# A change to a kernel

A Trainium2 kernel in raw Bass. Each change is traced through the code before it is run; then its result is given, and at the end why.

## The inputs

The reference program's inputs, by name, type and shape:

~~~text
x: float32 [4, 256, 256]
ctx_2048: float32 [4, 1601, 256]
mask_BxSx4224_bf0: bool [4, 256, 528]
L0_attn_w_qkv: float32 [768, 256]
L0_attn_w_out: float32 [256, 256]
L0_xattn_wq: float32 [256, 256]
L0_xattn_wk: float32 [256, 256]
L0_xattn_wv: float32 [256, 256]
L0_xattn_wo: float32 [256, 256]
L0_ffn_w_gate: float32 [1024, 256]
L0_ffn_w_up: float32 [1024, 256]
L0_ffn_w_down: float32 [256, 1024]
L1_attn_Wq: float32 [256, 2048]
L1_attn_Wkvc: float32 [256, 64]
L1_attn_Wkdec: float32 [64, 512]
L1_attn_Wvdec: float32 [64, 512]
L1_attn_Wqrope: float32 [256, 1024]
L1_attn_Wkrope: float32 [64, 256]
L1_attn_Wo: float32 [3072, 256]
L1_xattn_Wq: float32 [256, 256]
L1_xattn_Wg: float32 [256, 256]
L1_xattn_bg: float32 [256]
L1_xattn_Wkv: float32 [512, 256]
L1_xattn_Wo: float32 [256, 256]
L1_ffn_w_gate: float32 [256, 8]
L1_ffn_w1: float32 [8, 256, 512]
L1_ffn_w3: float32 [8, 256, 512]
L1_ffn_w2: float32 [8, 512, 256]
~~~

## The kernel

This version passes the check below. Parts that the changes do not touch are left out, as marked.

~~~python
import numpy as np
import concourse.bass as bass
from concourse import mybir
from contextlib import ExitStack
F32 = mybir.dt.float32
F32R = mybir.dt.float32r
BF16 = mybir.dt.bfloat16
U32 = mybir.dt.uint32
I32 = mybir.dt.int32
ACT = mybir.ActivationFunctionType
ALU = mybir.AluOpType
AX = mybir.AxisListType.X
P = 128
B, S, E = 4, 256, 256
KT = E // P
TPB = S // P
NT = B * TPB
LN_EPS = 1e-5
H0, D0, WIN = 16, 16, 64
D0P = 32
QUADS = P // D0P
GROUPS = KT * TPB
H0F = H0 // KT
CTX = 1601
CB = -(-CTX // P)
CLAST = CTX - (CB - 1) * P
CP = -(-CB // 2)
KEYS = CTX + S
CCOLS = [(0, 512), (512, 1024), (1024, KEYS - 511), (KEYS - 512, CTX)]
TCOLS = CCOLS[:3] + [(KEYS - 511, CTX)]
SCOLS = CCOLS[:2] + [(1024, KEYS - 512), (KEYS - 512, KEYS)]
RBLOCKS = [(0, 4), (4, 8), (8, CB)]
RSTEPS = (0, 1, 3)
NR = len(RBLOCKS) + 1
FF = 1024
QMAX = 127.0
Q_EPS = 1e-5
MAGIC = 1.5 * 2.0 ** 23
H1, KV1, HD, RD, LAT = 16, 4, 128, 64, 64
RH = RD // 2
SC1 = float(HD + RD) ** -0.5
PAIRS = H1 // 2
Z_EPS = 1e-6
DX = 16
HT = P // DX
NE, TOPK, FI = 8, 2, 512
CAP = 30.0
FM = FI // P
TOKENS = B * S
TILES = TOKENS * TOPK // P + NE - 1
ROWS = NE * TOKENS + (TILES - TOKENS * TOPK // P) * P
EXP_W = 2 * KT * FI + FM * E
ROW_W = E + 2
C_ID, C_WMASK, C_PAR, C_BLK, C_HM, C_TRI, C_COS, C_SIN, C_THR, C_EROW, C_TILE, C_TOK, C_N = (
    int(n) for n in np.cumsum([0, P, 2 * P, 2, P, 8, NE * NE, H1, H1, NE, NE, TILES, TOPK * NT]))
NEG = -1e30
LO, HI = 0, 1
KBANKS = (4, 5, 0, 1)
GATE_BANKS, QUERY_BANKS = (2, 7, 7, 7), (0, 1, 1, 1)
def constants():
    c = np.zeros((P, C_N), np.float32)
    c[:, C_ID:C_ID + P] = np.eye(P)
    q, k = np.arange(P)[:, None], np.arange(P)[None, :]
    d0 = q - k
    k1 = np.where(q < WIN, (k + WIN) % (2 * WIN), k)
    d1 = (q % WIN) + WIN - k1
    c[:, C_WMASK:C_WMASK + P] = np.where((d0 >= 0) & (d0 <= WIN), 0, NEG)
    c[:, C_WMASK + P:C_WMASK + 2 * P] = np.where((d1 >= 0) & (d1 <= WIN), 0, NEG)
    c[:, C_PAR:C_PAR + 2] = (q // D0) % 2 == np.arange(2)[None, :]
    c[:, C_BLK:C_BLK + P] = (q // D0) == (k // D0)
    c[:, C_HM:C_HM + 8] = (np.arange(P)[:, None] // D0) == np.arange(8)[None, :]
    c[:, C_TRI:C_TRI + NE * NE] = (np.arange(NE)[None, :] < np.arange(NE)[:, None]).reshape(1, -1)
    c[:, C_THR:C_THR + NE] = P * ROW_W * np.arange(NE)
    c[:, C_EROW:C_EROW + NE] = TOKENS * ROW_W * np.arange(NE)
    c[:, C_TILE:C_TILE + TILES] = np.arange(TILES)
    c[:, C_TOK:C_TOK + NT] = 1 + P * np.arange(NT)[None, :] + np.arange(P)[:, None]
    c[:, C_TOK + NT:C_TOK + 2 * NT] = TOKENS
    freqs = (1.0 / np.float32(10000.0) ** (np.arange(0, RD, 2, dtype=np.float32) / np.float32(RD))).astype(np.float32)
    ang = np.outer(np.arange(H1, dtype=np.float32), freqs).astype(np.float32)
    cos, sin = np.cos(ang.astype(np.float64)), np.sin(ang.astype(np.float64))
    g = np.arange(H1) // (H1 // KV1)
    turn = np.tile((cos[g] * cos + sin[g] * sin).T, (P // RH, 1))
    lean = np.tile((sin[g] * cos - cos[g] * sin).T, (P // RH, 1))
    c[:, C_COS:C_COS + H1] = turn
    c[:, C_SIN:C_SIN + H1] = np.where(np.arange(P)[:, None] % RD < RH, -lean, lean)
    return c
def causal_bias():
    d = np.where(np.arange(P)[:, None] >= np.arange(P)[None, :], 0, NEG)
    return np.concatenate([d, np.zeros((P, P)), d], 1).astype(np.float32)
def build(nc, d, xs, ys, out):
    with ExitStack() as ctx:
        def sb(name, shape, dt=F32):
            return ctx.enter_context(nc.sbuf_tensor(name, shape, dt))
        def same_place(**sizes):
            with ExitStack() as names:
                return [names.enter_context(nc.sbuf_tensor(name, [P, n], F32R)) for name, n in sizes.items()]
        def sem(name):
            return ctx.enter_context(nc.semaphore(name))
        class Region:
            def __init__(self, base, words):
                self.base, self.words = base, words
                self.at = 0
            def start(self, at=0):
                self.at = at
            def cut(self, *shape, dt=F32):
                n = int(np.prod(shape))
                words = -(-n // 2) if dt == BF16 else n
                assert self.at + words <= self.words, (self.at, words, self.words)
                v = arena[:, self.base + self.at:self.base + self.at + words]
                self.at += words
                if dt != F32:
                    v = v.bitcast(dt)
                names = " ".join("abcd"[:len(shape)])
                if len(shape) == 1:
                    return v
                return v.rearrange(f"p ({names}) -> p {names}", **dict(zip("abcd", shape)))
        PS_S = ctx.enter_context(nc.psum_tensor("banks03", [P, 4, 512], F32))
        PS_T = ctx.enter_context(nc.psum_tensor("banks45", [P, 2, 512], F32))
        PS = [PS_S[:, n, :] for n in range(4)] + [PS_T[:, n, :] for n in range(2)]
        PS += [ctx.enter_context(nc.psum_tensor(f"bank{n}", [P, 512], F32)) for n in (6, 7)]
        cst = sb("cst", [P, C_N])
        ident = cst[:, C_ID:C_ID + P]
        blk = cst[:, C_BLK:C_BLK + P]
        hmask = cst[:, C_HM:C_HM + 8]
        parity = cst[:, C_PAR:C_PAR + 2]
        tri = cst[:, C_TRI:C_TRI + NE * NE].rearrange("p (a b) -> p a b", a=NE)
        ident16 = sb("ident16", [P, P], BF16)
        cbias = sb("cbias", [P, 3 * P], BF16)
        ones = sb("ones", [P, P])
        magic = sb("magic", [P, 1])
        mhalf = sb("mhalf", [P, 1])
        x_ids = sb("x_ids", [P, NT, E + 2])
        x_row = x_ids[:, :, 0:E]
        xT = sb("xT", [P, KT, B * S])
        res = sb("res", [P, 4, E])
        stats = sb("stats", [P, 4, 6])
        mv = sb("mv", [P, 4, 2])
        nmr = sb("nmr", [P, 4])
        rstd = sb("rstd", [P, 4])
        w_qkv = sb("w_qkv", [P, KT, 3 * E])
        w_x0 = sb("w_x0", [P, 4, KT, E])
        w_x1_split, = same_place(w_x1_split=5 * KT * E)
        w_x1 = sb("w_x1", [P, 5, KT, E])
        wk_hi = sb("wk_hi", [P, KT, E], F32R)
        bg = sb("bg", [P, KT])
        kvd = sb("kvd", [P, B, KT, P + HT])
        w_ff = sb("w_ff", [P, 3, 2 * FF], BF16)
        k_lean = w_ff[0:RD, 2, :].bitcast(F32).rearrange("p (h c) -> p h c", h=H1)
        wabs = sb("wabs", [P, 3])
        wsc = sb("wsc", [P, 3])
        wsi = sb("wsi", [P, 3])
        w_kvc = sb("w_kvc", [P, KT, 2 * LAT])
        w_krT = sb("w_krT", [RD, 2, KV1, LAT])
        k_turn = sb("k_turn", [RD, H1, LAT])
        w_kd = sb("w_kd", [P, KV1, LAT])
        w_vd = sb("w_vd", [P, KV1, LAT])
        w_rt = sb("w_rt", [P, KT, NE])
        CT_W, CR_W = KT * CTX, CB * (E + 2)
        SLOT = CT_W + CR_W
        N2, N1, N3 = 3 * 2 * FF, -(-2 * SLOT // 8) * 8, 13312
        U2_split, U1_split, U3_split = same_place(U2_split=N2, U1_split=N1, U3_split=N3)
        arena = sb("arena", [P, N2 + N1 + N3])
        U2, U1, U3 = Region(0, N2), Region(N2, N1), Region(N2 + N1, N3)
        ctxT, ctxR = [None, None], [None, None]
        for n in (LO, HI):
            U1.start(n * SLOT)
            ctxT[n] = U1.cut(KT, CTX)
            ctxR[n] = U1.cut(CB, E + 2)
        U1.start(SLOT + CT_W)
        zeros = U1.cut(E + 2)
        U1.start(0)
        w_qe = U1.cut(KT, H1, LAT)
        w_vo = U1.cut(PAIRS, E)
        w_qT = U1.cut(H1, E)
        w_qrT = U1.cut(H1, E)[0:RD, :, :]
        w_mapT = U1.cut(E)
        U1.start(KT * H1 * LAT + PAIRS * E)
        w_vh = U1.cut(PAIRS, E)
        w_f32 = U2.cut(3, 2 * FF)
        U2.start(0)
        w_oh = U2.cut(H1, E)
        w_qh = U2.cut(KT, H1, LAT)
        qT = U3.cut(2, KT, S)
        kx = U3.cut(2, 2, 2, KT * 2 * WIN)
        sm = U3.cut(4, H0F, P)
        PT = U3.cut(2, H0F, P)
        vpad = U3.cut(2, 3, H0 * D0P)
        w_o0 = U3.cut(KT, E)
        oT = U3.cut(KT, S)
        U3.start(0)
        pair = lambda *shape: [U3.cut(*shape), U3.cut(*shape)]
        xq = pair(KT, S)
        xk = pair(KT, S)
        xv = pair(TPB, E)
        prob = U3.cut(KEYS + 1)[:, 0:KEYS]
        probT = pair(CB + TPB, P)
        ek_at = U3.at
        kf_lo = U3.cut(3, 2 * E)
        kf_at = U3.at
        kf_hi = U3.cut(2, 2 * E)
        xo = U3.cut(E)
        xoT = U3.cut(KT, P)
        fr = U3.cut(E)
        fq = U3.cut(NT, E, dt=BF16)
        U3.start(ek_at)
        m1 = U3.cut(KT, E + 2)
        U3.start(kf_at)
        m1T = U3.cut(KT, E)
        U3.start(2560)
        fqT = U3.cut(2, KT, S, dt=BF16)
        sg = U3.cut(2, 512)
        hh = U3.cut(2, FF)
        hr = U3.cut(FF)
        hq = U3.cut(2, FF, dt=BF16)
        hqT = U3.cut(2, FF // P, P, dt=BF16)
        U3.start(0)
        cT = U3.cut(2, S)
        dx = [U3.cut(2, KT, S), U3.cut(2, KT, S)]
        qe = U3.cut(3, S)
        cR = U3.cut(2, TPB, LAT)
        U3.start(4096)
        dp = U3.cut(6, 3, P)
        dpT = U3.cut(4, 3 * P)
        DO_RING = PAIRS + 2
        doT = pair(DO_RING, S)
        w_all = arena[:, 0:NE * EXP_W].rearrange("p (e w) -> p e w", e=NE)
        late = Region(NE * EXP_W, N2 + N1 + N3 - NE * EXP_W)
        eq = w_qkv[:, :, 0:2 * E]
        qf = w_ff[:, 0, :].bitcast(F32).rearrange("p (s k t) -> p s k t", s=2, k=KT)
        gate = w_x0
        before16, ones16 = w_ff[:, 1, 0:P], w_ff[:, 1, P:2 * P]
        eat = late.cut(2, KT, S)
        eav = late.cut(2, TPB, E)
        router_at = 9984 - (NE * EXP_W - N2 - N1) + B * KT * S
        late.start(0)
        xg = late.cut(2, E + 2)
        xgT = [late.cut(2, KT, P), late.cut(2, KT, P)]
        sa = late.cut(FI)
        hs = late.cut(FI)
        hT = late.cut(FM, P)
        yt = late.cut(2, E)
        mw = [w_x1[:, 0:4, :, :].rearrange("p a k e -> p (a k e)").rearrange("p (n f) -> p n f", n=2), late.cut(2, KT * FI)]
        assert late.at <= router_at
        late.start(router_at)
        rt = late.cut(NT, NE)
        rt2 = late.cut(NT, NE)
        wgt = late.cut(NT, NE)
        slots = late.cut(NT, NE)
        rtop = late.cut(NT)
        rsm = late.cut(NT)
        rsi = late.cut(NT)
        shi = late.cut(NT)
        ssm = late.cut(NT)
        w_lo, w_hi = late.cut(NT), late.cut(NT)
        rcmp = late.cut(TPB, NE, NE)
        rcm2 = late.cut(TPB, NE, NE)
        kept16 = late.cut(NT, NE, dt=BF16)
        rank = late.cut(NT, NE)
        ebase = late.cut(B, NE)
        tok_rows = late.cut(2, NT, dt=U32)
        y_ids = late.cut(2, dt=U32)
        chosen = late.cut(NT, NE)
        etiles = late.cut(NE)
        eends = late.cut(NE)
        eskip = late.cut(NE)
        tcmp = late.cut(TILES, NE)
        tab = late.cut(2, TILES)
        table = late.cut(2, TILES, dt=I32)
        y_lo = arena[:, 0:NT * E].rearrange("p (t e) -> p t e", t=NT)
        y_hi = arena[:, NT * E:2 * NT * E].rearrange("p (t e) -> p t e", t=NT)
        mx = sb("mx", [P, 4, H0F])
        rsum = sb("rsum", [P, 4, H0F])
        rinv = sb("rinv", [P, 4, H0F])
        bmx = sb("bmx", [P, 8])
        bsum = sb("bsum", [P, 8])
        fs = sb("fs", [P, NT, 8])
        fh = sb("fh", [P, 3, 8])
        dmx = sb("dmx", [P, 8, 2])
        dsm = sb("dsm", [P, 8, 2])
        dri = sb("dri", [P, 8, 2])
        eri = sb("eri", [P, TPB, KT * HT])
        names = """ld_x ld_q0 ld_k0 ld_v0 ld_rows ld_x01 ld_ctxT ld_ctxR ld_ffn_lat ld_cbias ld_wqo ld_out
            const_set ln_var ln_rstd ln_done xT_raw xT_done
            a_q a_k a_v a_q_sb a_k_sb a_v_sb a_vmix a_s a_add a_max a_exp a_rinv a_norm
            a_pt a_pt_act a_pt_dve a_o a_o_sb a_y a_y_sb ld_rest
            b_q b_k b_v hi_part lo_part c_Thi c_Tlo c_Rhi c_Rlo wk_split b_s b_max b_exp b_t b_pt_hi b_pt b_o b_o_sb b_ot b_ot_sb b_y
            x_k x_neg x_exp x_kf x_kf_hi x_kf_lo x_m1 x_m1_sb x_m1T x_m1T_sb x_kv x_kvbd
            w_abs w_sum w_scale w_round w_tern
            f_sc f_fac f_round f_q f_qT f_qT_sb f_gu f_sig f_h f_hsc f_hround f_hq f_hqT f_hqT_sb f_y
            d_w d_w_sb d_c d_c_sb d_rot d_q d_q_sb d_s d_max d_exp d_rinv d_norm
            d_t d_t_act d_t_dve d_o d_o_sb d_o_lo d_y
            e_g e_sig e_q e_exp e_qf e_nd e_av e_avT e_at e_y
            ld_zero_exp r_set r_log r_act r_exp r_v r_kept r_count r_rows m_ids r_scat r_table
            m_x0 m_x1 m_xT m_xT_sb m_xT_lo m_w_hi m_w_lo m_g m_u m_silu m_h m_hT m_hT_sb m_y m_y_sb m_st0 m_st1
            y_got01 y_got23 y_got45 y_got67
            dve_step pool_step""".split()
        G = {n: sem(n) for n in names}
        y_got = ("y_got01", "y_got23", "y_got45", "y_got67")
        d_parts = ["x0", "w0", "w1"]
        for p in range(B * PAIRS):
            if p % PAIRS == PAIRS - 2 and p // PAIRS + 1 < B:
                d_parts.append(f"x{p // PAIRS + 1}")
            if p + 2 < PAIRS:
                d_parts.append(f"w{p + 2}")
            if 0 <= p - 3 < PAIRS:
                d_parts.append(f"o{p - 3}")
        def split_of(part):
            return 3 * B + d_parts.index(part) + 1
        def score_bank(h):
            return PS[1 + h % 3]
        def r32(a):
            if a.dtype == F32R:
                return a
            at = a.offset
            if a.tensor.name == w_x1.name:
                t, rows = w_x1_split, 5 * KT * E
            else:
                t, rows = U2_split, N2
                if at >= N2:
                    t, rows, at = U1_split, N1, at - N2
                if at >= N1 and t is U1_split:
                    t, rows, at = U3_split, N3, at - N1
            assert at < rows
            return bass.AP(t, at, [[rows, a.ap[0][1]]] + list(a.ap[1:]))
        xs_words = xs.rearrange("r w -> (r w)").unsqueeze(1)
        block = ctx.enter_context(nc.Block())
        def PS_xT(stage, b):
            return PS[7] if stage == 1 and b > 1 else (PS[6], PS[0], PS[7], PS[6])[stage]
        NG = B * GROUPS
        def on_act(n):
            return n % GROUPS in (1, 2)
        def pt_done(n):
            count = sum(on_act(i) == on_act(n) for i in range(n + 1))
            return G["a_pt_act" if on_act(n) else "a_pt_dve"], count
        @block.sync
        def _(sp):
            def load(dst, src, s):
                sp.dma_start(dst, src).then_inc(G[s], 16)
            load(xT[:, :, 0:S], d["xT"][:, :, 0:S], "ld_x")
            for n, part in enumerate(("ld_q0", "ld_k0", "ld_v0")):
                load(w_qkv[:, :, n * E:(n + 1) * E], d["w_qkv"][:, :, n * E:(n + 1) * E], part)
                if n == 1:
                    load(cst[:, 0:C_BLK], d["cst"][:, 0:C_BLK], "ld_k0")
            load(xT[:, :, S:B * S], d["xT"][:, :, S:B * S], "ld_rest")
            load(w_o0, d["w_o0"], "ld_rest")
            load(x_row[:, :, :], d["x"].rearrange("(t p) e -> p t e", p=P), "ld_rows")
            load(cst[:, C_BLK:C_N], d["cst"][:, C_BLK:C_N], "ld_rows")
            for n in range(4):
                load(w_x0[:, n, :, :], d[f"w_x0_{n}"], "ld_x01")
            def load_ctxT(b):
                load(ctxT[LO], d["ctxT"][b], "ld_ctxT")
            def load_ctxR(b):
                src = d["ctx"][b]
                load(ctxR[LO][:, 0:CB - 1, 0:E], src[0:(CB - 1) * P, :].rearrange("(t p) e -> p t e", p=P), "ld_ctxR")
                load(ctxR[LO][0:CLAST, CB - 1, 0:E], src[(CB - 1) * P:CTX, :], "ld_ctxR")
            load_ctxT(0)
            load_ctxR(0)
            for n in range(5):
                load(w_x1[:, n, :, :], d[f"w_x1_{n}"], "ld_x01")
            load(bg[:, :], d["bg"], "ld_x01")
            for n in range(3):
                load(w_f32[:, n, :], d[f"w_f{n}"], "ld_ffn_lat")
            sp.wait_ge(G["const_set"], 6)
            xs_tiles = xs.rearrange("(t p) e -> p t e", p=P)
            for at in range(0, ROWS // P, NT):
                n = min(NT, ROWS // P - at)
                load(xs_tiles[:, at:at + n, :], zeros.unsqueeze(1).broadcast_to([P, n, E + 2]), "ld_zero_exp")
            load(w_kvc[:, :, :], d["w_kvc"], "ld_ffn_lat")
            load(w_krT[:, :, :, :], d["w_krT"], "ld_ffn_lat")
            load(w_kd[:, :, :], d["w_kd"], "ld_ffn_lat")
            load(w_vd[:, :, :], d["w_vd"], "ld_ffn_lat")
# ... lines 372 to 391 left out
            def load_rows(i, slot):
                row = sp.value_load(table[0:1, 1, bass.ds(i, 1)], min_val=0, max_val=ROWS - P)
                sp.dma_start(xg[:, slot, :], xs[bass.ds(row, P), :]).then_inc(G[f"m_x{slot}"], 16)
            def m_step(i, slot):
                sp.wait_ge(G["m_xT"], i + 1)
                sp.wait_ge(G["m_ids"], i + 1)
                load_rows(i + 2, slot)
            sp.wait_ge(G["r_table"], 2)
# ... lines 400 to 410 left out
            for t in range(0, NT, 2):
                for c, o in enumerate((y_lo, y_hi)):
                    at = 1 + c * TOKENS + t * P
                    load(o[:, t:t + 2, :], ys[at:at + 2 * P, :].rearrange("(t p) e -> p t e", p=P), y_got[t // 2])
            for t in range(NT):
                sp.wait_ge(G["ln_done"], 5 * NT + t + 1)
# ... lines 417 to 419 left out
        def _(pool):
            g = nc.gpsimd
            g.memset(ones[:, :], 1.0).then_inc(G["const_set"], 1)
            g.memset(vpad, 0.0).then_inc(G["const_set"], 1)
            g.memset(magic[:, :], MAGIC).then_inc(G["const_set"], 1)
            g.memset(mhalf[:, :], -0.5).then_inc(G["const_set"], 1)
            pool.wait_ge(G["const_set"], 2)
            g.tensor_scalar(r32(ctxR[LO][:, :, E:E + 2]), ones[:, 0:2 * CB].rearrange("p (t c) -> p t c", t=CB), 0.0, None, ALU.mult).then_inc(G["const_set"], 1)
            g.memset(zeros, 0.0).then_inc(G["const_set"], 1)
            pool.wait_ge(G["ld_k0"], 32)
            g.tensor_copy(ident16[:, :], ident).then_inc(G["const_set"], 1)
            pool.dma_start(cbias[:, :], d["cbias"]).then_inc(G["ld_cbias"], 16)
            steps = [0]
            def rstd_of(n, centre=False):
                s = n % 4
                pool.wait_ge(G["ln_var"], n + 1)
                g.tensor_scalar(rstd[:, s:s + 1], mv[:, s, 1:2], LN_EPS, None, ALU.add).then_inc(G["pool_step"], 1)
                steps[0] += 1
                pool.wait_ge(G["pool_step"], steps[0])
                g.tensor_tensor(rstd[:, s:s + 1], rstd[:, s:s + 1], mhalf[:, :], ALU.pow).then_inc(G["pool_step" if centre else "ln_rstd"], 1)
                if centre:
                    steps[0] += 1
                    pool.wait_ge(G["pool_step"], steps[0])
                    g.tensor_scalar(nmr[:, s:s + 1], mv[:, s, 0:1], rstd[:, s:s + 1], -1.0, ALU.mult, ALU.mult).then_inc(G["ln_rstd"], 1)
            def a_mixed_values(b):
                pool.wait_ge(G["a_v_sb"], b + 1)
                real = lambda w, lo, hi: vpad[lo:hi, b % 2, w, :].rearrange("p (h c d) -> p h c d", c=4, d=D0)[:, :, 0:4:3, :]
                pool.wait_ge(G["a_norm"], GROUPS * b + 1)
                for j, (w, lo, hi) in enumerate(((1, 0, WIN), (0, WIN, P))):
                    g.tensor_copy(real(2, lo, hi), real(w, lo, hi)).then_inc(G["a_vmix"], 1)
                    pool.wait_ge(G["a_vmix"], 2 * b + j + 1)
            for n in range(NG):
                b, i = divmod(n, GROUPS)
                if i == 1:
                    a_mixed_values(b)
                if i == 0 and b > 1:
                    for t in range(TPB):
                        rstd_of(2 * (b - 2) + t)
                if n == NG - 1:
                    for t in range(TPB):
                        rstd_of(2 * (B - 2) + t)
                pool.wait_ge(G["a_rinv"], n + 1)
                g.tensor_tensor(sm[:, n % 4, :, :], sm[:, n % 4, :, :],
                                rinv[:, n % 4, :].unsqueeze(2).broadcast_to([P, H0F, P]), ALU.mult).then_inc(G["a_norm"], 1)
            pool.wait_ge(G["ld_zero_exp"], 16 * (NE + 1))
            g.tensor_scalar(r32(ctxR[HI][:, :, E:E + 2]), ones[:, 0:2 * CB].rearrange("p (t c) -> p t c", t=CB), 1.0, None, ALU.mult).then_inc(G["const_set"], 1)
            pool.wait_ge(G["ld_rows"], 32)
            for c in range(TOPK):
                g.tensor_copy(x_ids[:, :, E + c], cst[:, C_TOK + c * NT:C_TOK + (c + 1) * NT]).then_inc(G["const_set"], 1)
            for t in range(TPB):
                rstd_of(2 * (B - 1) + t)
            each_head = lambda x: x.unsqueeze(1).broadcast_to([RD, H1 // KV1, LAT])
            table_of = lambda at, g1: cst[0:RD, at + g1 * (H1 // KV1):at + (g1 + 1) * (H1 // KV1)].unsqueeze(2).broadcast_to(
                [RD, H1 // KV1, LAT])
            def d_turned():
                pool.wait_ge(G["ld_ffn_lat"], 128)
                for g1 in range(KV1):
                    heads = slice(g1 * (H1 // KV1), (g1 + 1) * (H1 // KV1))
                    g.tensor_tensor(k_turn[:, heads, :], each_head(w_krT[:, 0, g1, :]), table_of(C_COS, g1), ALU.mult).then_inc(G["d_rot"], 1)
                    g.tensor_tensor(k_lean[:, heads, :], each_head(w_krT[:, 1, g1, :]), table_of(C_SIN, g1), ALU.mult).then_inc(G["d_rot"], 1)
                for g1 in range(KV1):
                    heads = slice(g1 * (H1 // KV1), (g1 + 1) * (H1 // KV1))
                    pool.wait_ge(G["d_rot"], 2 * g1 + 2)
                    g.tensor_tensor(k_turn[:, heads, :], k_turn[:, heads, :], k_lean[:, heads, :], ALU.add).then_inc(G["d_rot"], 1)
            for b in range(B):
                if b > 0:
                    rstd_of(NT + 2 * b - 1)
                rstd_of(NT + 2 * b)
                if b == 0:
                    d_turned()
            rstd_of(2 * NT - 1)
            for n in range(NT):
                rstd_of(2 * NT + n, centre=True)
            pool.wait_ge(G["ld_x01"], 160)
            g.tensor_scalar(bg[:, :], bg[:, :], 0.5, None, ALU.mult).then_inc(G["const_set"], 1)
            def norm_p(p):
                for h in (2 * p, 2 * p + 1):
                    pool.wait_ge(G["d_rinv"], h + 1)
                    for j, (a, z) in enumerate(((0, 1), (1, 3))):
                        g.tensor_scalar(dp[:, h % 6, a:z, :], dp[:, h % 6, a:z, :], dri[:, h % 8, j:j + 1], 1.0,
                                        ALU.mult, ALU.mult).then_inc(G["d_norm"], 1)
            for p in range(B * PAIRS + 1):
                b, q = divmod(p, PAIRS)
                if p > 0:
                    norm_p(p - 1)
                if q == 5 and b > 0:
                    for t in range(TPB):
                        rstd_of(3 * NT + 2 * (b - 1) + t)
            def e_rstd(n):
                for t in range(TPB):
                    rstd_of(n + t, centre=True)
            def r_scatter(b):
                pool.wait_ge(G["r_rows"], 2 * b + 2)
                pool.wait_ge(G["ln_done"], 4 * NT + 2 * b + 2)
                if b == 0:
                    pool.wait_ge(G["const_set"], 10)
                for t in range(2 * b, 2 * b + 2):
                    for c in range(TOPK):
                        z = E + 1 + c
                        g.indirect_dma_start(xs_words, bass.IndirectOffsetOnAxis(ap=tok_rows[:, c, t:t + 1], axis=0),
                                             x_ids[:, t, 0:z], None).then_inc(G["r_scat"], 16)
            e_rstd(4 * NT - 2)
            e_rstd(4 * NT)
            e_rstd(4 * NT + 2)
            r_scatter(0)
            e_rstd(4 * NT + 4)
            r_scatter(1)
            e_rstd(4 * NT + 6)
            r_scatter(2)
            r_scatter(3)
            def m_ids(i):
                slot = i % 2
                pool.wait_ge(G[f"m_x{slot}"], 16 * (i // 2 + 1))
                if i >= 2:
                    pool.wait_ge(G[f"m_st{slot}"], 16 * (i // 2))
                g.tensor_scalar(y_ids[:, slot:slot + 1], xg[:, slot, E:E + 1], xg[:, slot, E + 1:E + 2], None, ALU.add).then_inc(G["m_ids"], 1)
            m_ids(0)
            for i in range(TILES):
                slot = i % 2
                if i + 1 < TILES:
                    m_ids(i + 1)
                else:
                    pool.wait_ge(G[f"m_st{1 - slot}"], 16 * ((i + 1) // 2))
                pool.wait_ge(G["m_ids"], i + 1)
                pool.wait_ge(G["m_y_sb"], i + 1)
                g.indirect_dma_start(ys, bass.IndirectOffsetOnAxis(ap=y_ids[:, slot:slot + 1], axis=0),
                                     yt[:, slot, :], None).then_inc(G[f"m_st{slot}"], 16)
            for t in range(NT):
                n = 5 * NT + t
                rstd_of(n)
                pool.wait_ge(G["ln_rstd"], 5 * NT + 2 * t + 1)
                g.tensor_scalar(nmr[:, n % 4:n % 4 + 1], mv[:, n % 4, 0:1], rstd[:, n % 4:n % 4 + 1], -1.0,
                                ALU.mult, ALU.mult).then_inc(G["ln_rstd"], 1)
        @block.scalar
        def _(act):
            a = nc.scalar
            def xT_copy(stage, b):
                n = stage * B + b
                act.wait_ge(G["xT_raw"], n + 1)
                a.activation(xT[:, :, b * S:(b + 1) * S], PS_xT(stage, b)[:, :].rearrange("p (k t) -> p k t", k=KT),
                             ACT.Copy).then_inc(G["xT_done"], 1)
            def a_query(b):
                act.wait_ge(G["a_q"], b + 1)
                a.activation(qT[:, b % 2, :, :], PS[6][:, :].rearrange("p (k t) -> p k t", k=KT), ACT.Copy,
                             scale=float(D0) ** -0.5).then_inc(G["a_q_sb"], 1)
            def a_keys(b):
                act.wait_ge(G["a_k"], b + 1)
                if b == 0:
                    act.wait_ge(G["ld_k0"], 32)
                src = PS[7 if b == 0 else 6][:, :].rearrange("p (n a c) -> p n a c", a=2, c=WIN)
                for j in range(2):
                    a.activation(kx[:, b % 2, j, :, :].rearrange("p a (n c) -> p n a c", c=WIN), src, ACT.Copy,
                                 scale=parity[:, j:j + 1]).then_inc(G["a_k_sb"], 1)
            def a_values(b):
                act.wait_ge(G["a_v"], b + 1)
                if b == 0:
                    act.wait_ge(G["const_set"], 2)
                if b >= 2:
                    act.wait_ge(G["a_o"], b - 1)
                a.activation(vpad[:, b % 2, 0:2, :].rearrange("p w (h c d) -> p (w h) c d", c=4, d=D0)[:, :, 0:4:3, :],
                             PS[6][:, :].rearrange("p (h c d) -> p h c d", c=2, d=D0), ACT.Copy).then_inc(G["a_v_sb"], 1)
            def a_outT(b):
                act.wait_ge(G["a_o"], b + 1)
                if b > 0:
                    act.wait_ge(G["a_y"], b)
                a.activation(oT, PS[7][:, :].rearrange("p (k t) -> p k t", k=KT), ACT.Copy).then_inc(G["a_o_sb"], 1)
            def a_weightsT(n):
                act.wait_ge(G["a_pt"], n + 1)
                a.activation(PT[:, n % 2, :, :], PS_T[:, :, :].rearrange("p w (h q) -> p (w h) q", q=P),
                             ACT.Copy).then_inc(G["a_pt_act"], 1)
            a_query(0)
            a_keys(0)
            a_values(0)
            for n in range(NG):
                b, i = divmod(n, GROUPS)
                act.wait_ge(G["a_max"], n + 1)
                for h in range(H0F):
                    a.activation(sm[:, n % 4, h, :], sm[:, n % 4, h, :], ACT.Exp, bias=mx[:, n % 4, h:h + 1],
                                 accum_out=rsum[:, n % 4, h:h + 1]).then_inc(G["a_exp"], 1)
                if n >= 1 and on_act(n - 1):
                    a_weightsT(n - 1)
                if i == 3 and b + 1 < B:
                    a_values(b + 1)
                if i == 0 and b + 1 < B:
                    a_query(b + 1)
                if i == 1:
                    if b > 0:
                        a_outT(b - 1)
                    if b + 1 < B:
                        a_keys(b + 1)
                if i == 2 and b >= 2:
                    xT_copy(0, b - 2)
            def hi(out, src, s, **k):
                a.activation(r32(out), src, ACT.Copy, **k).then_inc(G[s], 1)
            def c_split(b):
                act.wait_ge(G["ld_ctxT"], 16 * (b + 1))
                for lo, z in TCOLS:
                    hi(ctxT[HI][:, :, lo:z], ctxT[LO][:, :, lo:z], "c_Thi")
            def c_split_rows(c):
                lo, z = RBLOCKS[c]
                full = min(z, CB - 1)
                hi(ctxR[HI][:, lo:full, 0:E], ctxR[LO][:, lo:full, 0:E], "c_Rhi")
                if z == CB:
                    hi(ctxR[HI][0:CLAST, CB - 1, 0:E], ctxR[LO][0:CLAST, CB - 1, 0:E], "c_Rhi")
            def b_exp(u):
                act.wait_ge(G["b_max"], u + 1)
                for c, (lo, z) in enumerate(SCOLS):
                    a.activation(prob[:, lo:z], PS[c][:, 0:z - lo], ACT.Exp, bias=bmx[:, 4:5],
                                 accum_out=bsum[:, c:c + 1]).then_inc(G["b_exp"], 1)
            def b_probT(u, c):
                nb = 4 if c < 3 else 3
                act.wait_ge(G["b_t"], 4 * u + c + 1)
                hi(probT[HI][:, 4 * c:4 * c + nb, :], PS[4 + c % 2][:, 0:nb * P].rearrange("p (j q) -> p j q", j=nb), "b_pt_hi")
            def b_oT(u):
                act.wait_ge(G["b_ot"], u + 1)
                a.activation(xoT, PS[7 if u % 2 else 6][:, 0:KT * P].rearrange("p (k t) -> p k t", k=KT),
                             ACT.Copy).then_inc(G["b_ot_sb"], 1)
            def f_round(t):
                act.wait_ge(G["f_sc"], t + 1)
                if t > 0:
                    act.wait_ge(G["f_q"], t)
                a.activation(fr, x_row[:, t, :], ACT.Identity, scale=fs[:, t, 2:3],
                             bias=magic[:, :]).then_inc(G["f_round"], 1)
            def x_exp(n):
                c = n % CP
                words = 2 * E if c < CP - 1 else E
                act.wait_ge(G["x_k"], n + 1)
                if n >= 3:
                    act.wait_ge(G["x_m1"], n - 2)
                low = kf_lo[:, n % 3, 0:words]
                a.activation(low, PS[KBANKS[c % 4]][:, 0:words], ACT.Relu, scale=-1.0).then_inc(G["x_neg"], 1)
                act.wait_ge(G["x_neg"], n + 1)
                a.activation(low, low, ACT.Exp, scale=-1.0).then_inc(G["x_exp"], 1)
            act.wait_ge(G["ld_x01"], 160)
            hi(wk_hi[:, :, :], w_x1[:, 0, :, :], "wk_split")
            c_split(0)
            def b_split_q(b):
                act.wait_ge(G["b_q"], b + 1)
                hi(xq[HI], PS[0][:, :].rearrange("p (k t) -> p k t", k=KT), "hi_part", scale=float(E) ** -0.5)
            def b_split_k(b):
                act.wait_ge(G["b_k"], b + 1)
                hi(xk[HI], PS[1][:, :].rearrange("p (k t) -> p k t", k=KT), "hi_part")
            def b_split_v(b):
                act.wait_ge(G["b_v"], b + 1)
                hi(xv[HI], PS[2][:, :].rearrange("p (t e) -> p t e", t=TPB), "hi_part")
# ... lines 665 to 709 left out
            def d_folded(t):
                act.wait_ge(G["d_w"], 2 * t + 1)
                a.activation(w_mapT, PS[7][:, 0:E], ACT.Copy).then_inc(G["d_w_sb"], 1)
                a.activation(w_vo[:, t, :], PS[7][:, E:2 * E], ACT.Copy).then_inc(G["d_w_sb"], 1)
            def d_turned_back(t):
                act.wait_ge(G["d_w"], 2 * t + 2)
                a.activation(w_qe[:, :, 2 * t:2 * t + 2, :],
                             PS[7][:, 0:2 * KT * LAT].rearrange("p (k h c) -> p k h c", k=KT, h=2),
                             ACT.Copy).then_inc(G["d_w_sb"], 1)
            def d_latent(b):
                act.wait_ge(G["d_c"], b + 1)
                a.activation(cT[:, b % 2, :], PS[7][:, 0:S], ACT.Copy, scale=SC1).then_inc(G["d_c_sb"], 1)
                a.activation(cR[:, b % 2, :, :], PS[7][:, S:S + TPB * LAT].rearrange("p (t c) -> p t c", t=TPB),
                             ACT.Copy).then_inc(G["d_c_sb"], 1)
            def f_rowsT(b):
                act.wait_ge(G["f_qT"], b + 1)
                a.activation(fqT[:, b % 2, :, :], PS[0][:, 0:S].bitcast(BF16).rearrange("p (k t) -> p k t", k=KT),
                             ACT.Copy).then_inc(G["f_qT_sb"], 1)
# ... lines 728 to 738 left out
            def f_rows(t):
                n = 2 * NT + t
                act.wait_ge(G["ln_rstd"], n + 1)
                a.activation(x_row[:, t, :], res[:, n % 4, :], ACT.Identity, scale=rstd[:, n % 4:n % 4 + 1],
                             bias=nmr[:, n % 4:n % 4 + 1]).then_inc(G["ln_done"], 1)
            def d_split_x(b):
                if b >= 2:
                    act.wait_ge(G["d_q"], PAIRS * (b - 1))
                hi(dx[HI][:, b % 2, :, :], xT[:, :, b * S:(b + 1) * S], "hi_part")
            def d_split_w(q):
                hi(w_qh[:, :, 2 * q:2 * q + 2, :], w_qe[:, :, 2 * q:2 * q + 2, :], "hi_part")
            def d_split_out(q):
                hi(w_vh[:, q, :], w_vo[:, q, :], "hi_part")
# ... lines 752 to 803 left out
            def e_rows(n):
                act.wait_ge(G["ln_rstd"], n + 1)
                a.activation(x_row[:, n % NT, :], res[:, n % 4, :], ACT.Identity, scale=rstd[:, n % 4:n % 4 + 1],
                             bias=nmr[:, n % 4:n % 4 + 1]).then_inc(G["ln_done"], 1)
            def r_tanh(b):
                act.wait_ge(G["r_log"], b + 1)
                a.activation(rt[:, 2 * b:2 * b + 2, :], PS[7][:, 0:TPB * NE].rearrange("p (t e) -> p t e", t=TPB), ACT.Tanh,
                             scale=1.0 / CAP).then_inc(G["r_act"], 1)
            NP = B * PAIRS
# ... lines 813 to 875 left out
            a.activation(rt, rt2, ACT.Exp, scale=CAP).then_inc(G["r_exp"], 1)
            def m_rows(i, slot, used=None):
                act.wait_ge(G["m_y"], i + 1)
                if used is not None:
                    act.wait_ge(G[f"m_st{slot}"], used)
                a.activation(yt[:, slot, :], PS[4][:, 0:E], ACT.Copy).then_inc(G["m_y_sb"], 1)
            def m_tokens(i, slot):
                act.wait_ge(G["m_xT"], i + 1)
                hi(xgT[HI][:, slot, :, :], PS[5][:, 0:KT * P].rearrange("p (k t) -> p k t", k=KT), "m_xT_sb")
            def expert(i):
                return act.value_load(table[0:1, 0, bass.ds(i, 1)], min_val=0, max_val=NE - 1)
            def m_weights(e, n):
                hi(mw[HI][:, n:n + 1, :], w_all[:, bass.ds(e, 1), n * KT * FI:(n + 1) * KT * FI], "m_w_hi")
            def m_step(i, h, slot, first=False, last=False, used=True):
                act.wait_ge(G["m_g"], i + 1)
# ... lines 891 to 899 left out
                if not first:
                    m_rows(i - 1, 1 - slot, (h if slot else h - 1) * 16 if used else None)
            act.wait_ge(G["ld_zero_exp"], 16 * (2 * NE + 1))
            act.wait_ge(G["r_table"], 1)
# ... lines 904 to 922 left out
        def _(dve):
            v = nc.vector
            steps = [0]
            def step(ins):
                ins.then_inc(G["dve_step"], 1)
                steps[0] += 1
                return steps[0]
            def link(ins):
                ins.then_inc(G["dve_step"], 1)
                steps[0] += 1
                dve.wait_ge(G["dve_step"], steps[0])
            def ln_begin(n, add):
                s = n % 4
                link(add(res[:, s, :]))
                link(v.bn_stats(stats[:, s, :], res[:, s, :]))
                v.bn_aggr(mv[:, s, :], stats[:, s, :]).then_inc(G["ln_var"], 1)
            def ln_end(n):
                s, t = n % 4, n % NT
                dve.wait_ge(G["ln_rstd"], n + 1)
                v.tensor_scalar(x_row[:, t, :], res[:, s, :], mv[:, s, 0:1], rstd[:, s:s + 1], ALU.subtract,
                                ALU.mult).then_inc(G["ln_done"], 1)
            def add_rows(bank, at, t):
                return lambda o: v.tensor_tensor(o, PS[bank][:, at:at + E], x_row[:, t, :], ALU.add)
# ... lines 946 to 953 left out
            def a_max(n):
                dve.wait_ge(G["a_add"], n + 1)
                v.tensor_reduce(mx[:, n % 4, :], sm[:, n % 4, :, :], AX, ALU.max, negate=True).then_inc(G["a_max"], 1)
            def a_rinv(n):
                dve.wait_ge(G["a_exp"], H0F * (n + 1))
                v.reciprocal(rinv[:, n % 4, :], rsum[:, n % 4, :]).then_inc(G["a_rinv"], 1)
            def a_weightsT(n):
                dve.wait_ge(G["a_pt"], n + 1)
                v.tensor_copy(PT[:, n % 2, :, :], PS_T[:, :, :].rearrange("p w (h q) -> p (w h) q", q=P)).then_inc(G["a_pt_dve"], 1)
# ... lines 963 to 992 left out
            def lo(out, src, high, s):
                v.tensor_tensor(r32(out), src, r32(high).bitcast(F32), ALU.subtract).then_inc(G[s], 1)
            def c_split(b):
                for c, (at, z) in enumerate(TCOLS):
                    dve.wait_ge(G["c_Thi"], 4 * b + c + 1)
                    lo(ctxT[LO][:, :, at:z], ctxT[LO][:, :, at:z], ctxT[HI][:, :, at:z], "c_Tlo")
# ... lines 999 to 1016 left out
            def b_probT(u, c):
                nb = 4 if c < 3 else 3
                dve.wait_ge(G["b_pt_hi"], 4 * u + c + 1)
                lo(probT[LO][:, 4 * c:4 * c + nb, :], PS[4 + c % 2][:, 0:nb * P].rearrange("p (j q) -> p j q", j=nb),
                   probT[HI][:, 4 * c:4 * c + nb, :], "b_pt")
            def b_rinv(u):
                dve.wait_ge(G["b_exp"], 4 * u + 4)
                link(v.tensor_reduce(bsum[:, 4:5], bsum[:, 0:4], AX, ALU.add))
                link(v.reciprocal(bsum[:, 5:6], bsum[:, 4:5]))
            def b_out(u):
                dve.wait_ge(G["b_o"], u + 1)
                v.tensor_scalar(xo, PS[7][:, 0:E], bsum[:, 5:6], None, ALU.mult).then_inc(G["b_o_sb"], 1)
            def f_scales(t):
                j = t
# ... lines 1031 to 1034 left out
            def f_quant(t):
                dve.wait_ge(G["f_round"], t + 1)
                v.tensor_scalar(fq[:, t, :], fr, MAGIC, QMAX, ALU.subtract, ALU.min).then_inc(G["f_q"], 1)
            def f_factors(a, z):
                dve.wait_ge(G["f_sc"], z)
                v.tensor_tensor(fs[:, a:z, 3:5], fs[:, a:z, 1:2].broadcast_to([P, z - a, 2]),
                                wsc[:, 0:2].unsqueeze(1).broadcast_to([P, z - a, 2]), ALU.mult).then_inc(G["f_fac"], 1)
            def b_ln(u):
                dve.wait_ge(G["b_y"], u + 1)
                ln_begin(NT + u, add_rows(7 if u % 2 else 6, 0, u))
# ... lines 1045 to 1050 left out
            def b_split_q(b):
                dve.wait_ge(G["hi_part"], 3 * b + 1)
                v.scalar_tensor_tensor(out=r32(xq[LO]), in0=PS[0][:, :].rearrange("p (k t) -> p k t", k=KT), scalar=float(E) ** -0.5,
                                       in1=r32(xq[HI]).bitcast(F32), op0=ALU.mult, op1=ALU.subtract).then_inc(G["lo_part"], 1)
            def b_split_k(b):
                dve.wait_ge(G["hi_part"], 3 * b + 2)
                lo(xk[LO], PS[1][:, :].rearrange("p (k t) -> p k t", k=KT), xk[HI], "lo_part")
            def b_split_v(b):
                dve.wait_ge(G["hi_part"], 3 * b + 3)
                lo(xv[LO], PS[2][:, :].rearrange("p (t e) -> p t e", t=TPB), xv[HI], "lo_part")
            def x_low(n):
                words = 2 * E if n % CP < CP - 1 else E
                dve.wait_ge(G["x_kf_hi"], n + 1)
                lo(kf_lo[:, n % 3, 0:words], kf_lo[:, n % 3, 0:words], kf_hi[:, n % 2, 0:words], "x_kf_lo")
            def w_quant(n):
                dve.wait_ge(G["w_round"], n + 1)
                if n == 2:
                    dve.wait_ge(G["d_rot"], 3 * KV1)
                link(v.tensor_scalar(w_f32[:, n, :], w_f32[:, n, :], MAGIC, 1.0, ALU.subtract, ALU.min))
                v.tensor_scalar(w_ff[:, n, :], w_f32[:, n, :], -1.0, None, ALU.max).then_inc(G["w_tern"], 1)
            b_split_q(0)
            b_split_k(0)
            b_split_v(0)
            a_weightsT(NG - 1)
            for b in range(B):
# ... lines 1076 to 1117 left out
                for k in range(KT):
                    v.tensor_scalar(kvd[:, b, k, P:P + HT], hmask, m1[:, k, E:E + 1], None, ALU.mult).then_inc(G["dve_step"], 1)
                    steps[0] += 1
                v.tensor_tensor(kvd[:, b, :, 0:P], PS[6][:, 0:KT * P].rearrange("p (k e) -> p k e", k=KT),
# ... lines 1122 to 1139 left out
            def f_hidden(t):
# ... lines 1141 to 1147 left out
                link(v.tensor_scalar(fh[:, i % 3, 1:2], fh[:, i % 3, 0:1], fs[:, i, 4:5], Q_EPS, ALU.mult, ALU.max))
                link(v.tensor_scalar(fh[:, i % 3, 1:2], fh[:, i % 3, 1:2], 1.0 / QMAX, None, ALU.mult))
                link(v.reciprocal(fh[:, i % 3, 2:3], fh[:, i % 3, 1:2]))
                v.tensor_tensor(fh[:, i % 3, 3:4], fh[:, i % 3, 2:3], fs[:, i, 4:5], ALU.mult).then_inc(G["f_hsc"], 1)
                v.tensor_tensor(fh[:, i % 3, 4:5], fh[:, i % 3, 1:2], wsc[:, 2:3], ALU.mult).then_inc(G["dve_step"], 1)
                steps[0] += 1
            def f_hidden_quant(t):
                j = t % 2
                dve.wait_ge(G["f_hround"], t + 1)
                v.tensor_scalar(hq[:, j, :], hr, MAGIC, QMAX, ALU.subtract, ALU.min).then_inc(G["f_hq"], 1)
# ... lines 1158 to 1164 left out
            def d_split_x(b):
                dve.wait_ge(G["hi_part"], split_of(f"x{b}"))
                lo(dx[LO][:, b % 2, :, :], xT[:, :, b * S:(b + 1) * S], dx[HI][:, b % 2, :, :], "lo_part")
            def d_split_w(q):
                dve.wait_ge(G["hi_part"], split_of(f"w{q}"))
                pair = w_qe[:, :, 2 * q:2 * q + 2, :]
                lo(pair, pair, w_qh[:, :, 2 * q:2 * q + 2, :], "lo_part")
            def d_split_out(q):
                dve.wait_ge(G["hi_part"], split_of(f"o{q}"))
                lo(w_vo[:, q, :], w_vo[:, q, :], w_vh[:, q, :], "lo_part")
# ... lines 1175 to 1194 left out
            def d_query(p):
                dve.wait_ge(G["d_q"], p + 1)
                v.tensor_copy(qe[:, p % 3, :], PS[0][:, 0:S]).then_inc(G["d_q_sb"], 1)
            def d_weightsT(p):
                h = 2 * p + 1
                dve.wait_ge(G["d_t"], h + 1)
                v.tensor_copy(dpT[:, h % 4, :], PS[5][:, 0:3 * P]).then_inc(G["d_t_dve"], 1)
            def d_rinv(p):
                for h in (2 * p, 2 * p + 1):
                    dve.wait_ge(G["d_exp"], 2 * h + 2)
                    v.reciprocal(dri[:, h % 8, :], dsm[:, h % 8, :]).then_inc(G["d_rinv"], 1)
            def d_ln(t):
                dve.wait_ge(G["d_y"], t + 1)
                ln_begin(3 * NT + t, add_rows(6, 0, t) if t == NT - 1 else add_rows(7, t % TPB * E, t))
            def d_outputs(p):
                dve.wait_ge(G["d_o_sb"], p + 1)
                lo(doT[LO][:, p % DO_RING, :], PS[6][:, 0:S], doT[HI][:, p % DO_RING, :], "d_o_lo")
            NP = B * PAIRS
# ... lines 1213 to 1243 left out
            def r_rank(b):
# ... lines 1245 to 1252 left out
                link(v.tensor_reduce(rank[:, at, :], rcmp, AX, ALU.add))
                v.tensor_scalar(kept16[:, at, :], rank[:, at, :], float(TOPK), None, ALU.is_lt).then_inc(G["r_kept"], 1)
            def r_place(b):
                at = slice(2 * b, 2 * b + 2)
# ... lines 1257 to 1268 left out
            def r_top():
                link(v.tensor_reduce(rtop, rt, AX, ALU.max))
                v.tensor_tensor(rt2, rt, each(rtop), ALU.subtract).then_inc(G["r_v"], 1)
# ... lines 1272 to 1325 left out
            v.tensor_scalar(before16, cbias[:, 0:P], 0.0, float(ROW_W), ALU.is_lt, ALU.mult).then_inc(G["r_set"], 1)
            v.tensor_scalar(ones16, ones[:, :], float(ROW_W), None, ALU.mult).then_inc(G["r_set"], 1)
            d_ln(NT - 2)
            e_gated(0)
# ... lines 1330 to 1367 left out
            link(v.scalar_tensor_tensor(out=tab[:, 1, :], in0=tile_no, scalar=float(P), in1=tab[:, 1, :], op0=ALU.mult, op1=ALU.add))
            v.tensor_scalar(table[:, 0, :], tab[:, 0, :], float(NE - 1), None, ALU.min).then_inc(G["r_table"], 1)
            v.tensor_copy(table[:, 1, :], tab[:, 1, :]).then_inc(G["r_table"], 1)
            r_soften()
            r_weights()
            def m_hidden(i):
                dve.wait_ge(G["m_silu"], i + 1)
                dve.wait_ge(G["m_u"], i + 1)
                v.tensor_tensor(hs, sa, PS[1][:, :], ALU.mult).then_inc(G["m_h"], 1)
            def m_hiddenT(i):
                dve.wait_ge(G["m_hT"], i + 1)
                v.tensor_copy(hT, PS[2][:, :].rearrange("p (m t) -> p m t", m=FM)).then_inc(G["m_hT_sb"], 1)
            def expert(i):
                return dve.value_load(table[0:1, 0, bass.ds(i, 1)], min_val=0, max_val=NE - 1)
            def m_weights(i, e, n):
                dve.wait_ge(G["m_w_hi"], i * 2 + n + 1)
                lo(mw[LO][:, n:n + 1, :], w_all[:, bass.ds(e, 1), n * KT * FI:(n + 1) * KT * FI], mw[HI][:, n:n + 1, :], "m_w_lo")
            def m_tokens(i, slot):
                dve.wait_ge(G["m_xT_sb"], i + 1)
                lo(xgT[LO][:, slot, :, :], PS[5][:, 0:KT * P].rearrange("p (k t) -> p k t", k=KT), xgT[HI][:, slot, :, :], "m_xT_lo")
# ... lines 1388 to 1410 left out
            def add_first(t):
                return v.scalar_tensor_tensor(out=res[:, t % 4, :], in0=y_lo[:, t, :], scalar=w_lo[:, t:t + 1], in1=x_row[:, t, :],
                                              op0=ALU.mult, op1=ALU.add)
            def add_second(t):
                return v.scalar_tensor_tensor(out=res[:, t % 4, :], in0=y_hi[:, t, :], scalar=w_hi[:, t:t + 1], in1=res[:, t % 4, :],
                                              op0=ALU.mult, op1=ALU.add)
            def row_stats(t):
                return v.bn_stats(stats[:, t % 4, :], res[:, t % 4, :])
# ... lines 1419 to 1432 left out
        def _(pe):
            def mm(o, w, x, start=True, stop=True, **k):
                return nc.tensor.matmul(o, w, x, start=start, stop=stop, **k)
            def project(o, w, x):
                for k in range(KT):
                    ins = mm(o, w(k), x(k), start=k == 0, stop=k == KT - 1)
                return ins
# ... lines 1440 to 1491 left out
            def kx_window(at, b, f, first, second):
                place = lambda s: s[1] * KT * 2 * WIN + (2 * f + s[0]) * WIN
                whole = kx[at, b % 2, :, :, :]
                start = whole.offset + place(first)
                return bass.AP(whole.tensor, start, [whole.ap[0], [2 * KT * 2 * WIN, 2], [place(second) - place(first), 2], [1, WIN]])
            def a_transpose(n):
                pe.wait_ge(G["a_norm"], n + 1)
# ... lines 1499 to 1524 left out
            def a_project_out(b):
                pe.wait_ge(G["a_o_sb"], b + 1)
                for t in range(TPB):
                    ins = project(PS[7][:, t * E:(t + 1) * E], lambda k: oT[:, k, t * P:(t + 1) * P], lambda k: w_o0[:, k, :])
                ins.then_inc(G["a_y"], 1)
            def split(o, w, x, start=True, stop=True):
                mm(o, r32(w[HI]), r32(x[HI]), start=start, stop=False)
                mm(o, r32(w[HI]), r32(x[LO]), start=False, stop=False)
                return mm(o, r32(w[LO]), r32(x[HI]), start=False, stop=stop)
# ... lines 1534 to 1544 left out
            def b_project_q(b):
                b_project(b, 0, "b_q")
            def b_project_k(b):
                b_project(b, 1, "b_k")
# ... lines 1549 to 1586 left out
            def key_block(n):
                if n < CB:
                    return n * P, min((n + 1) * P, CTX)
                return CTX + (n - CB) * P, CTX + (n - CB + 1) * P
# ... lines 1591 to 1610 left out
            def b_project_out(u):
                pe.wait_ge(G["b_ot_sb"], u + 1)
                ins = project(PS[7 if u % 2 else 6][:, 0:E], lambda k: xoT[:, k, :], lambda k: w_x0[:, 3, k, :])
                ins.then_inc(G["b_y"], 1)
# ... lines 1615 to 1930 left out
            def e_query(b):
                pe.wait_ge(*((G["d_q_sb"], NP) if b == 0 else (G["d_exp"], 4 * NP) if b == 1 else (G["e_qf"], b)))
                e_feature_rows(QUERY_BANKS[b], b, 2, "e_q")
# ... lines 1934 to 1980 left out
            NP = B * PAIRS
# ... lines 1982 to 2045 left out
            def expert(i):
                return pe.value_load(table[0:1, 0, bass.ds(i, 1)], min_val=0, max_val=NE - 1)
            def m_tokens(slot, count):
                pe.wait_ge(G[f"m_x{slot}"], count)
                for k in range(KT):
                    ins = mm(PS[5][:, k * P:(k + 1) * P], xg[:, slot, k * P:(k + 1) * P], ident, is_transpose=True)
                ins.then_inc(G["m_xT"], 1)
            def m_half(i, n, slot, s):
# ... lines 2054 to 2063 left out
            def m_down(i, e, free=True):
# ... lines 2065 to 2067 left out
                for m in range(FM):
                    at = 2 * KT * FI + m * E
                    ins = mm(PS[4][:, 0:E], hT[:, m, :], w_all[:, bass.ds(e, 1), at:at + E], start=m == 0, stop=m == FM - 1)
                ins.then_inc(G["m_y"], 1)
            def m_step(i, h, slot, first=False, last=False, free=True):
# ... lines 2073 to 2094 left out
def pack(w):
    return np.ascontiguousarray(w.reshape(-1, P, w.shape[1]).transpose(1, 0, 2))
def kernel(**inputs):
# ... lines 2098 to 2112 left out
    for n, k in enumerate(("gate", "up", "down")):
        a[f"w_f{n}"] = pack(i[f"L0_ffn_w_{k}"].T).reshape(P, 2 * FF)
    a["w_kvc"] = pack(np.concatenate([i["L1_attn_Wkvc"]] * 2, axis=1))
    halves = lambda w, h: w.reshape(-1, h, RH, 2).transpose(0, 1, 3, 2).reshape(-1, h, RD)
    w_kr = halves(i["L1_attn_Wkrope"], KV1).transpose(2, 1, 0)
    a["w_krT"] = np.ascontiguousarray(np.stack([w_kr, np.concatenate([w_kr[RH:], w_kr[:RH]])], axis=1))
    a["w_kd"] = np.ascontiguousarray(i["L1_attn_Wkdec"].reshape(LAT, KV1, HD).transpose(2, 1, 0))
    a["w_vd"] = np.ascontiguousarray(i["L1_attn_Wvdec"].reshape(LAT, KV1, HD).transpose(2, 1, 0))
# ... lines 2121 to 2124 left out
    per = lambda w: w.reshape(NE, -1, P, w.shape[2]).transpose(2, 0, 1, 3).reshape(P, NE, -1)
    a["w_exp"] = np.concatenate([per(i[f"L1_ffn_w{n}"]) for n in (1, 3, 2)], axis=2)
    nc = bacc.Bacc("TRN2", target_bir_lowering=False, num_devices=1)
    dr = {k: nc.dram_tensor(f"in_{k}", v.shape, F32, kind="ExternalInput").ap() for k, v in a.items()}
    out = nc.dram_tensor("out", (B * S, E), F32, kind="ExternalOutput").ap()
    xs = nc.dram_tensor("xs", (ROWS, E + 2), F32, kind="Internal").ap()
    ys = nc.dram_tensor("ys", (1 + TOPK * TOKENS, E), F32, kind="Internal").ap()
    build(nc, dr, xs, ys, out)
    r = run(nc, [{f"in_{k}": v for k, v in a.items()}], core_ids=[0])
    return r.results[0]["out"].reshape(B, S, E)
~~~

## The check

Each version is built for the chip and then run in the instruction-level simulator with its race detector on. The run must end, and the outputs must be finite and agree with the reference within bounds. A version can fail by a data race, a semaphore race, a deadlock, NaN or inf, wrong values, a read of memory that it has not written, or a refusal by the build. The simulator fills memory that was never written with NaN and refuses most reads of bytes that still belong to an earlier tile.

## Change 1, to the kernel above

~~~diff
--- before.py
+++ after.py
@@ -51,6 +51,7 @@
 ROWS = NE * TOKENS + (TILES - TOKENS * TOPK // P) * P
 EXP_W = 2 * KT * FI + FM * E
 ROW_W = E + 2
+Y_IDS = 4
 C_ID, C_WMASK, C_PAR, C_BLK, C_HM, C_TRI, C_COS, C_SIN, C_THR, C_EROW, C_TILE, C_TOK, C_N = (
     int(n) for n in np.cumsum([0, P, 2 * P, 2, P, 8, NE * NE, H1, H1, NE, NE, TILES, TOPK * NT]))
 NEG = -1e30
@@ -258,7 +259,7 @@
         rank = late.cut(NT, NE)
         ebase = late.cut(B, NE)
         tok_rows = late.cut(2, NT, dt=U32)
-        y_ids = late.cut(2, dt=U32)
+        y_ids = late.cut(Y_IDS, dt=U32)
         chosen = late.cut(NT, NE)
         etiles = late.cut(NE)
         eends = late.cut(NE)
@@ -528,21 +529,19 @@
             r_scatter(2)
             r_scatter(3)
             def m_ids(i):
-                slot = i % 2
+                slot, place = i % 2, i % Y_IDS
                 pool.wait_ge(G[f"m_x{slot}"], 16 * (i // 2 + 1))
-                if i >= 2:
-                    pool.wait_ge(G[f"m_st{slot}"], 16 * (i // 2))
-                g.tensor_scalar(y_ids[:, slot:slot + 1], xg[:, slot, E:E + 1], xg[:, slot, E + 1:E + 2], None, ALU.add).then_inc(G["m_ids"], 1)
+                if i >= Y_IDS:
+                    pool.wait_ge(G[f"m_st{slot}"], 16 * ((i - Y_IDS) // 2 + 1))
+                g.tensor_scalar(y_ids[:, place:place + 1], xg[:, slot, E:E + 1], xg[:, slot, E + 1:E + 2], None, ALU.add).then_inc(G["m_ids"], 1)
             m_ids(0)
             for i in range(TILES):
-                slot = i % 2
+                slot, place = i % 2, i % Y_IDS
                 if i + 1 < TILES:
                     m_ids(i + 1)
-                else:
-                    pool.wait_ge(G[f"m_st{1 - slot}"], 16 * ((i + 1) // 2))
                 pool.wait_ge(G["m_ids"], i + 1)
                 pool.wait_ge(G["m_y_sb"], i + 1)
-                g.indirect_dma_start(ys, bass.IndirectOffsetOnAxis(ap=y_ids[:, slot:slot + 1], axis=0),
+                g.indirect_dma_start(ys, bass.IndirectOffsetOnAxis(ap=y_ids[:, place:place + 1], axis=0),
                                      yt[:, slot, :], None).then_inc(G[f"m_st{slot}"], 16)
             for t in range(NT):
                 n = 5 * NT + t
~~~

### Trace

1. The hunks in order.
   - Constants: `Y_IDS = 4` is added.
   - `late` region: `y_ids` grows from 2 to 4 U32 words, and every later cut (`chosen` to `table`) moves up 2 words.
   - `m_ids(i)`: the SBUF place becomes `i % 4`. The wait on `m_st{slot}` moves from `i >= 2`, `16 * (i // 2)` to `i >= 4`, `16 * ((i - 4) // 2 + 1)`.
   - Scatter loop: the offsets are read from `y_ids[:, place:place + 1]`, and the last trip's `else` wait on `m_st{1 - slot}` is removed.
   - Semaphores touched: `m_st0`, `m_st1`, `m_ids`. DRAM touched: `ys`. PSUM: none.

2. Space. EXP_W = 2*2*512 + 4*256 = 3072, so `w_all` takes 24576 words. N2 = 6144, SLOT = 3202 + 3354 = 6556, N1 = 13112 and N3 = 13312, for a total of 32568. `late` therefore has 7992 words.
   `router_at` = 9984 - (24576 - 19256) + 2048 = 6712. The router cuts run 256 + 40 + 16 + 256 + 32 + 64 + 32 + 16 = 712 up to `y_ids`. Then come 4 + 64 + 24 + 184 + 46 + 46 = 368 (366 before), which makes 1080. The end is 7792, that is 200 words inside `assert self.at + words <= self.words`. The build has room.

3. Does the 2-word shift meet live data of another phase? In U3 terms the router begins at 31288 - 19256 = 12032, and the table now ends at 13112. `doT` spans 4096 + 2304 + 1536 = 7936 to 13056. `chosen` moves from 12746..12810 to 12748..12812; both straddle ring entries 8 and 9, whose boundary is 12800. `tab` moves from 13018..13064 to 13020..13066, and `table` still starts beyond 13056. The shift brings no entry of `doT` under `chosen` or `tab` that was not already there. `y_ids` is at 12744..12748; it is first written by `m_ids(0)` after tile 0's row load, which follows `sp.wait_ge(G["r_table"], 2)`, far behind the attention phase. No new alias arises.

4. Operands. `y_ids[:, place:place + 1]` is a [128, 1] U32 column in SBUF, at a 4-byte address, written by a GpSimd `tensor_scalar` and used as the offsets of an indirect DMA from GpSimd. Only the column differs from the old operand. Column 3 is written by `m_ids(3)` before scatter 3 reads it, and `pool.wait_ge(G["m_ids"], i + 1)` asks for 4 there. No column is read unwritten.

5. Is a column rewritten while a scatter still reads it? TILES = 1024*2/128 + 7 = 23.
   - `m_ids(4)`: place 0, last read by scatter 0. The wait is `m_st0 >= 16*(0//2 + 1)` = 16, the first scatter on `m_st0`.
   - `m_ids(5)`: place 1, wait `m_st1 >= 16`, scatter 1.
   - `m_ids(12)`: place 0, scatter 8 is the fifth on `m_st0`, wait 16*(8//2 + 1) = 80.
   - `m_ids(22)`: place 2, scatter 18 is the tenth on `m_st0`, wait 160.
   These counts fit the ring, so the offsets themselves are safe.

6. Can two scatters on the same `m_st` be in flight, so that mixed increments meet a wait? Scatter i waits for `m_y_sb >= i + 1`. That increment comes from ACT's `m_rows(i, ...)`, with `act.wait_ge(G[f"m_st{slot}"], used)` before the copy into `yt`. The call passes `(h if slot else h - 1) * 16`. For step 2h + 1, the row tile is 2h, and h even scatters came before it. For step 2h, the row tile is 2h - 1, and h - 1 odd ones came before it. So `yt` reuse and scatter i both follow completion of scatter i - 2. At most one scatter per semaphore is outstanding, and the new waits for scatter i - 4 are met by complete counts. The semaphores close.

7. Is `xg` still protected? `m_ids(i)` reads `xg[:, slot, E:E+2]`, and SP's `m_step` waits for both `m_xT` and `m_ids` at i + 1 before `load_rows(i + 2, slot)`. That is unchanged. `m_ids` may now run one tile ahead without waiting for stores, but its load is covered by `m_x{slot}` at 16*(i//2 + 1). This closes.

8. What else did the removed waits order? Before the change, trip i first ran `m_ids(i + 1)`, which waited for `m_st{(i+1)%2} >= 16 * ((i + 1) // 2)`. With i = 7 that is `m_st0 >= 64`: four even scatters, 0, 2, 4, 6. So scatter 6 was complete before scatter 7 was issued. In general scatter i - 1 was complete before scatter i.
   On the last trip, i = 22, the `else` waited for `m_st1 >= 16*11`, that is scatter 21. No `y_ids` column was to be rewritten there, so that line ordered one scatter behind the other.
   After the change, trip 7 runs `m_ids(8)`, which waits for `m_st0 >= 16*((8 - 4)//2 + 1)` = 48, that is scatter 4. Trip 22 has no such wait. Scatters 6 and 7, and 21 and 22, are left unordered by Pool.

9. Does another path order scatter i - 1 before scatter i? `m_y_sb >= i + 1` goes back to ACT's wait on scatter i - 2 (step 6). `m_ids >= i + 1` goes back to scatter i - 4. The printed row loads and token transposes wait on `m_x`, `m_xT` and `m_ids`, not on `m_st`. Parts of ACT's and PE's tile steps are left out; the printed `m_rows` carries the `m_st` wait for the `yt` slot of the other parity. Both scatters are issued by GpSimd, but the Trainium skill's DMA page states that two DMAs through one engine or queue are not ordered in their writes, and that only the completion semaphore orders them.

10. Do adjacent scatters write the same bytes of `ys`? The `yt` slots and `y_ids` columns differ, so DRAM decides. The offset is column E plus column E + 1. Real rows carry a token id 1..1024, or that plus 1024, unique over the two choices. Every row of `xs` not filled by a routing scatter is zero from `load(xs_tiles..., zeros...)`, so its id is 0 + 0 = 0 and its output goes to `ys` row 0. `ys` has 1 + 2048 rows, and the final loads begin at `at = 1 + c * TOKENS + t * P`, so row 0 is a dump row.

11. Are there adjacent tiles that both hold padding? The 2048 real rows fill at most 2048 of 23*128 = 2944, so 896 rows are padding. Seven spare tiles are provided, one for each expert's partial tile beyond the 16 full ones. The tile count used is the sum of ceil(n_e / 128); where it is below 23, the tail tiles are pure padding. A run of 20 used tiles, for example, leaves tiles 20, 21 and 22 all writing only row 0. At the opposite end, 23 used tiles for eight experts with 896 padding rows also forces neighbours with padding: full tiles number at most 16 and at least 7 of 23 hold padding, with any expert of fewer than 128 rows directly behind another's partial last tile. Neighbouring tiles that both write row 0 are thus expected for ordinary routing, certainly where two tail tiles are spare.

12. Does it change the output? Row 0 is never loaded back, so the values stay right whichever write lands last. The fault is only the unordered pair of writes. The routing scatters into `xs` also go out without waits between them, yet their rows are unique per token and choice, so they are no precedent for row 0.

13. Weighing. Space, offsets, ring counts, `yt` and semaphores close. The finding is that scatter i - 1 and scatter i can both be in flight and both write `ys` row 0, since the old place-recycling wait and the removed `else` were what serialized them. No value goes wrong and no cycle arises. The forecast is a data race in DRAM between consecutive scatters; the remaining doubt is whether the detector resolves indirect rows that precisely.

Verdict before the run: it fails with a data race (chance of passing: 20 in 100).

### Result

The version failed with a data race.

~~~text
RaceCondition: Single-core race (core 0)
WRITE(ys) without proper synchronization with prior op WRITE(ys) that updates m_st1 to 160, but this WRITE only waited on m_st1 >= 144. Both are SDMA packets (numbered per (queue, engine) ring, over the whole run, in the order their producers registered them): prior is packets on SWDGE queue 0 (qPoolDynamic) engines 8,9,10,11,12,13,14,15 (#36 on engine 0); current is packets on SWDGE queue 0 (qPoolDynamic) engines 0,1,2,3,4,5,6,7,8,9,10,11,12,13,14,15 (#37 on engine 0): the two DMAs spray these bytes over their engines differently (or the simulator does not know which engine moves which byte o [cut]
Prior Instruction I-986 :  PL DMACopy out=[dt.float32@ys_set:[[256, 2049], [1, 256]]] in=[dt.float32@arena_set+27908:[[32568, 128], [1, 256]], dt.uint32@arena_set+32003:[[32568, 128], [1, 1]], R[Pool_last_index_984]] queue=qPoolDynamic mode=Copy oob_is_err=True cce_op=AluOpType.bypass single_packet=False ant_dge_precooked=False  update:S[m_st1]+=16
Current Instruction I-994 :  PL DMACopy out=[dt.float32@ys_set:[[256, 2049], [1, 256]]] in=[dt.float32@arena_set+27652:[[32568, 128], [1, 256]], dt.uint32@arena_set+32000:[[32568, 128], [1, 1]], R[Pool_last_index_992]] queue=qPoolDynamic mode=Copy oob_is_err=True cce_op=AluOpType.bypass single_packet=False ant_dge_precooked=False  update:S[m_st0]+=16
~~~

## Trying a fix

Steps 8 to 13 found this. `I-986` is scatter 19 (`y_ids` column 3, raising `m_st1` to 160); `I-994` is scatter 20 (column 0). `m_ids(21)` supplies the 144, which covers scatter 17. Row 0 of `ys` needs scatter 19 complete. The message is cut.

~~~diff
--- before.py
+++ after.py
@@ -542,4 +542,6 @@
                 pool.wait_ge(G["m_ids"], i + 1)
                 pool.wait_ge(G["m_y_sb"], i + 1)
+                if i > 0:
+                    pool.wait_ge(G[f"m_st{1 - slot}"], 16 * ((i + 1) // 2))
                 g.indirect_dma_start(ys, bass.IndirectOffsetOnAxis(ap=y_ids[:, place:place + 1], axis=0),
                                      yt[:, slot, :], None).then_inc(G[f"m_st{slot}"], 16)
~~~

Before scatter i the other parity has issued (i + 1) // 2 scatters, so the wait covers scatter i - 1: 160 for scatter 20, 176 for scatter 22. Scatter i - 1 never depends on scatter i, so no cycle arises. `m_ids(i + 1)` still runs ahead of that wait, and the four columns keep their counts. No space is added. The remaining risk is a second fault, perhaps in left-out lines, that the first race hid. Chance of passing: 92 in 100.

The patched version passed the check.

The run confirms that the added wait closes the reported race; the patched version was not run on a chip. The patch cures the fault: each scatter now follows its predecessor's completion. It gives up overlap between neighbouring scatters. `m_ids(i + 1)` can still run before scatter i - 1 completes. The `i >= Y_IDS` wait in `m_ids(i)` is implied, since trip i - 3 has already waited for scatter i - 4; scatter i - 2 has only been issued by then.

## Why change 1 failed

The deciding rule, from the Trainium skill's DMA page, is that DMAs through one engine or queue are not ordered in their writes. Before the change, the wait in `m_ids(i + 1)` that recycled two places also serialized the stores, and the `else` did so for the last trip. On a chip (not run) the writes would also be unordered, but the printed loads start at `at = 1 + ...`, so row 0 is not read there and only the checker objects.

The trace in hindsight. The forecast was right, and by the real cause. Steps 8 to 10 decided it: the removed waits, no other path, and row 0 as the shared target. The step 2 layout agrees with the message: 24576 + 6712 + 712 = 32000.

Step 11 is false where 23 used tiles "also forces neighbours with padding": seven experts with three tiles and one with two, each with only its last tile partial, make 23 with no partial tiles adjacent. Nor are its seven spare tiles "one for each expert's partial tile beyond the 16 full ones": that example has 15 full tiles and eight partial ones. The spare-tail case stands.

Step 13's doubt about the detector is largely settled: it objected, and its first report is at 19 and 20 although scatters 6 and 7 were equally unwaited, which suggests that it resolves rows. The message prints only the whole 2049-row view, so row 0 as the shared target is likely rather than shown. Steps 6 and 9 rested partly on left-out lines of the tile loops; the pass of the patched version agrees with step 6.

To carry over. When a wait is relaxed or removed, list everything that it ordered, not only the buffer that it recycles: here, consecutive indirect stores to DRAM whose padding rows share one dump row, which their common queue does not order.
